# A change to a kernel

A Trainium2 kernel in raw Bass. Each change is traced through the code before it is run; then its result is given, and at the end why.

## The inputs

From the reference program:

~~~python
kernel_name = 'mk_xattn_ffn_d2_seqx_r8_b5e570'
~~~

The reference program's inputs, by name, type and shape:

~~~text
x: float32 [8, 256, 128]
ctx_768: float32 [8, 256, 96]
mask_BxS2_bk0: bool [8, 256]
L0_xattn_ln_x_g: float32 [96]
L0_xattn_ln_x_b: float32 [96]
L0_xattn_ln_l_g: float32 [128]
L0_xattn_ln_l_b: float32 [128]
L0_xattn_qn_g: float32 [64]
L0_xattn_kn_g: float32 [64]
L0_xattn_Wq: float32 [128, 128]
L0_xattn_Wkv: float32 [256, 96]
L0_xattn_Wlkv: float32 [256, 128]
L0_xattn_Wo: float32 [128, 128]
L0_xattn_bo: float32 [128]
L0_ffn_wqkv: float32 [2, 128, 1536]
L0_ffn_q_scale: float32 [2, 64]
L0_ffn_k_scale: float32 [2, 64]
L0_ffn_wo: float32 [2, 512, 128]
L0_ffn_ln_g: float32 [2, 128]
L0_ffn_ln_b: float32 [2, 128]
L0_ffn_w1: float32 [2, 128, 682]
L0_ffn_b1: float32 [2, 682]
L0_ffn_w2: float32 [2, 341, 128]
L0_ffn_b2: float32 [2, 128]
L1_xattn_Wq: float32 [128, 512]
L1_xattn_Wk: float32 [96, 512]
L1_xattn_Wv: float32 [96, 512]
L1_xattn_Wo: float32 [512, 128]
L1_xattn_bo: float32 [128]
L1_ffn_clip_x: float32 [1]
L1_ffn_clip_down: float32 [1]
L1_ffn_w_gate: float32 [352, 128]
L1_ffn_w_up: float32 [352, 128]
L1_ffn_w_down: float32 [128, 352]
~~~

## The kernel

This version passes the check below. Parts that the changes do not touch are left out, as marked.

~~~python
from contextlib import ExitStack
import numpy as np
import concourse.bass as bass
from concourse import mybir
from concourse.alu_op_type import AluOpType as ALU
ACT = mybir.ActivationFunctionType
AXX = mybir.AxisListType.X
F32 = mybir.dt.float32
BF16 = mybir.dt.bfloat16
U8 = mybir.dt.uint8
U32 = mybir.dt.uint32
P = 128
B, S, D, DC = 8, 256, 128, 96
T = B * S // P
DH = 64
HA = 2
H = 8
INNER = H * DH
WINDOW = 64
HID = int(D * 4 * 2 / 3)
# ... lines 21 to 26 stand in the diff
N_CONST = 10
A_LOADS = 13
QCH = [(0, 128), (128, 128), (256, IQ - 256)]
# ... lines 30 to 37 stand in the diff
TAIL = {k: [n for s in v for n in s if n[0].isupper()] for k, v in PIECES.items()}
PER_BATCH = {k: len(FRONT[k]) + len(TAIL[k]) for k in PIECES}
assert all(len(FRONT[k]) % 2 == 0 and len(TAIL[k]) % 2 == 0 for k in PIECES)
UNIT_BASE = {"A": 0, "B": B * UNITS["A"], "C": B * UNITS["A"] + DEPTH * B * UNITS["B"]}
PIECE_BASE = {"A": 0, "B": B * PER_BATCH["A"], "C": B * (PER_BATCH["A"] + DEPTH * PER_BATCH["B"])}
def unit_base(ph, layer):
    return UNIT_BASE[ph] + layer * (B * UNITS["B"]) if ph == "B" else UNIT_BASE[ph]
def piece_turn(ph, layer, where, b, name):
    half = PIECE_BASE[ph] // 2
    if ph == "B":
        half = layer * (B * PER_BATCH["B"] // 2) + half
    nf, n = len(FRONT[ph]), PER_BATCH[ph]
    if where == "front":
        at, names = 0, FRONT[ph]
    elif where == "first":
        at, names = nf, FRONT[ph]
    elif where == "tail":
        at, names = B * n - len(TAIL[ph]), TAIL[ph]
    else:
        at = 2 * nf - n
        names = TAIL[ph] if where == "last" else [m for s in PIECES[ph] for m in s]
        half = b * (n // 2) + half
    k = names.index(name)
    return k % 2, half + (at + k - k % 2) // 2
def pieces_before(ph, layer, where, b):
    half = PIECE_BASE[ph] // 2
    if ph == "B":
        half = layer * (B * PER_BATCH["B"] // 2) + half
    if where == "first":
        return half + len(FRONT[ph]) // 2
    return b * (PER_BATCH[ph] // 2) + half + (2 * len(FRONT[ph]) - PER_BATCH[ph]) // 2
def pieces_of(ph, slot, where):
    return [n for n in PIECES[ph][slot]
            if (where != "first" or n[0].islower()) and (where != "last" or n[0].isupper())]
def unit(ph, s):
    if ph == "A":
# ... lines 74 to 81 left out
def over_batches(eng, body):
    body(0, 0, "first")
    with eng.Fori(0, (B - 2) // 2) as i:
        body(i * 2 + 1, 1, "mid")
        body(i * 2 + 2, 0, "mid")
# ... lines 87 to 90 left out
def program(nc, t_in, out):
    sems = {}
    def sem(name):
        if name not in sems:
            sems[name] = ctx.enter_context(nc.semaphore(name))
        return sems[name]
    def wait_apart(eng, *waits):
        for which, value in waits:
            eng.wait_ge(which, value)
        eng.sem_inc(sem("apart"), 1)
    with ExitStack() as ctx:
        def sb(name, shape, dt=F32):
            return ctx.enter_context(nc.sbuf_tensor(name, shape, dt))
        PS = ctx.enter_context(nc.psum_tensor("PS", [P, 8, 512], F32))
        SB, TB, OB, FB = 0, 2, 4, 6
        x = sb("x", [P, T, D])
        y = sb("y", [P, T, D])
        xy = sb("xy", [P, T, D])
        big = sb("big", [P, 3 * T * P])
        hq = big[:].rearrange("p (c t) -> p c t", c=3)
        lat = big[:, 0:T * D].rearrange("p (t d) -> p t d", t=T)
        qT = big[:, T * D:T * D + 8 * S].rearrange("p (a c s) -> p a c s", a=2, c=4)
        kT = big[:, T * D + 8 * S:T * D + 16 * S].rearrange("p (a c s) -> p a c s", a=2, c=4)
        hh2 = big[:, 0:3 * 512].rearrange("p (c t) -> p c t", c=3)
        ctxs = sb("ctxs", [P, T, DC])
        ctxT = sb("ctxT", [DC, B, S])
        mv = sb("mv", [P, T, 2])
        rstd = sb("rstd", [P, T])
        mvl = sb("mvl", [P, T, 2])
        rstdl = sb("rstdl", [P, T])
        mvc = sb("mvc", [P, T, 2])
        rstdc = sb("rstdc", [P, T])
        bst = sb("bst", [P, T, 6])
        bst2 = sb("bst2", [P, T, 6])
        ltmp = sb("ltmp", [P, T])
        neghalf = sb("neghalf", [P, T])
# ... lines 127 to 204 left out
        wsc = sb("wsc", [P, 8])
        winv = sb("winv", [P, 8])
        gus = sb("gus", [P, 8])
        diag = sb("diag", [P, P])
        dsc = sb("dsc", [P, D])
        qt = sb("qt", [P, 2, 512])
        zqb = sb("zqb", [P, 512], BF16)
        zqT = sb("zqT", [P, 512], BF16)
        hqb = sb("hqb", [P, 3, 512], BF16)
        am = sb("am", [P, T])
        am2 = sb("am2", [P, 12])
        sc = sb("sc", [P, 16])
        clips = sb("clips", [P, 2])
        yout = sb("yout", [P, 2, 4, D])
        qTf, kTf = qT.rearrange("p a c s -> p a (c s)"), kT.rearrange("p a c s -> p a (c s)")
        def psb(k):
            return PS[:, k, :].bitcast(BF16)
        full, free = [sem("piece_full0"), sem("piece_full1")], [sem("piece_free0"), sem("piece_free1")]
        def scores_at(ph, s, n=None):
            return PS[:, SB + s % 2, 0:n or 512]
        def probs(ph, s):
            if ph == "B" and s >= 2:
                return pz[:, s % 2, :, WINDOW:S], pz[:, s % 2].rearrange("p n k -> p (n k)")
            return pb[:, s % 2, :], pb[:, s % 2, :]
        block = ctx.enter_context(nc.Block())
        @block.sync
        def _(sp):
            def load(dst, src, name):
                sp.dma_start(dst, src).then_inc(sem(name), 16)
            def row(a):
# ... lines 235 to 242 stand in the diff
            load(wcA[:], t_in["WkvT"], "ld_A")
            load(woA[:], t_in["WoT"], "ld_A")
            load(boA[:], row(t_in["L0_xattn_bo"]).broadcast_to([P, D]), "ld_A")
            load(colA[:, 0:1], col(t_in["L0_xattn_ln_l_g"]), "ld_A")
            load(colA[:, 1:2], col(t_in["L0_xattn_ln_l_b"]), "ld_A")
            load(colA[0:DC, 2:3], col(t_in["L0_xattn_ln_x_g"]), "ld_A")
            load(colA[0:DC, 3:4], col(t_in["L0_xattn_ln_x_b"]), "ld_A")
# ... lines 250 to 255 stand in the diff
            load(shift_m[:], t_in["shift_m"], "ld_B0")
            load(carry_m[:], t_in["carry_m"], "ld_B0")
            def load_wo(dst, src, name):
                for m in range(2):
                    for r in range(2):
                        pair = src[(4 * m + 2 * r) * DH:(4 * m + 2 * r + 2) * DH]
                        load(dst[r * DH:(r + 1) * DH, 2 * m:2 * m + 2], pair.rearrange("(e d) n -> d e n", e=2), name)
            def later_loads():
                load(ctxT[:], t_in["ctxT"], "ld_C")
                load(wqC[:], t_in["L1_xattn_Wq"], "ld_C")
                load(wkC[:], t_in["L1_xattn_Wk"], "ld_C")
                load(wvC[:], t_in["L1_xattn_Wv"], "ld_C")
                load_wo(woC, t_in["L1_xattn_Wo"], "ld_C")
                load(boC[:], row(t_in["L1_xattn_bo"]).broadcast_to([P, D]), "ld_C")
                sp.wait_ge(sem("const"), N_CONST)
                for k, name in enumerate(("L1_ffn_w_gate", "L1_ffn_w_up")):
                    load(wgu[:, k, 0:2, :], t_in[name][0:256].rearrange("(c p) n -> p c n", p=P), "ld_D")
                    load(wgu[0:IQ - 256, k, 2, :], t_in[name][256:IQ], "ld_D")
                load(wdn[:], t_in["L1_ffn_w_down"], "ld_D")
                load(clips[:, 0:1], t_in["L1_ffn_clip_x"].rearrange("(o n) -> o n", o=1).broadcast_to([P, 1]), "ld_D")
                load(clips[:, 1:2], t_in["L1_ffn_clip_down"].rearrange("(o n) -> o n", o=1).broadcast_to([P, 1]), "ld_D")
            def attention_weights(layer):
                load(wqkv[:], t_in["L0_ffn_wqkv"][layer], "ld_wqkv")
                load_wo(woB, t_in["L0_ffn_wo"][layer], "ld_wqkv")
                load(qkg[:, 0, :], t_in["L0_ffn_q_scale"][layer:layer + 1, :].broadcast_to([P, DH]), "ld_wqkv")
                load(qkg[:, 1, :], t_in["L0_ffn_k_scale"][layer:layer + 1, :].broadcast_to([P, DH]), "ld_wqkv")
            def ffn_weights(layer):
                load(w1[:], t_in["L0_ffn_w1"][layer], "ld_w12")
                load(w2[:, 0:2, :], t_in["L0_ffn_w2"][layer, 0:256].rearrange("(c p) n -> p c n", p=P), "ld_w12")
                load(w2[0:HID - 256, 2, :], t_in["L0_ffn_w2"][layer, 256:HID], "ld_w12")
                for g in range(2):
                    for c, (c0, m) in enumerate(HCH):
# ... lines 288 to 299 left out
                attention_weights(layer)
                sp.wait_ge(sem("y_ready"), layer * B + B)
                ffn_weights(layer)
            with sp.Fori(0, 4) as g:
                sp.wait_ge(sem("y_out"), g + 1)
                sp.dma_start(out[bass.ds(g * 2, 2)].rearrange("b (j p) d -> p (b j) d", p=P),
                             x[:, bass.ds(g * 4, 4), :]).then_inc(sem("stored"), 16)
            sp.wait_ge(sem("stored"), 4 * 16)
        @block.gpsimd
        def _(pool):
            tt, ts = nc.gpsimd.tensor_tensor, nc.gpsimd.tensor_scalar
            for m in (ident, identb, ones, onesb, neghalf):
                nc.gpsimd.memset(m[:], 0.0 if m is ident or m is identb else -0.5 if m is neghalf else 1.0) \
                    .then_inc(sem("const0"), 1)
            pool.wait_ge(sem("const0"), 5)
            for m in (ident, identb):
                nc.gpsimd.affine_select(out=m[:], in_=m[:], compare_op=ALU.not_equal, fill=1.0, base=0,
                                        pattern=[[-1, P]], channel_multiplier=1).then_inc(sem("const"), 1)
            nc.gpsimd.memset(negr[:], -ROUND).then_inc(sem("const"), 1)
            nc.gpsimd.memset(wgu[:, :, 2, :], 1.0).then_inc(sem("const"), 1)
            nc.gpsimd.memset(am2[:], 0.0).then_inc(sem("const"), 1)
            for p in range(2):
                nc.gpsimd.memset(VA[:, p, :, :, DH:VW], 1.0).then_inc(sem("const"), 1)
            nc.gpsimd.memset(pz[:], 0.0).then_inc(sem("const"), 1)
            nc.gpsimd.memset(maskb[:], 0.0).then_inc(sem("const"), 1)
            nc.gpsimd.memset(hB[:], 0.0).then_inc(sem("const"), 1)
            def rsqrt(dst, src, tmp, lift, op, tmp_sem, nth, scale=None):
                if scale is None:
                    ts(tmp, src, lift, None, op).then_inc(sem(tmp_sem), 1)
                else:
                    ts(tmp, src, scale, lift, ALU.mult, op).then_inc(sem(tmp_sem), 1)
# ... lines 331 to 343 stand in the diff
                tt(zx[:], x[:, bass.ds(b * 2, 2), :], mvt[:, 0:2, 0:1].broadcast_to([P, 2, D]), ALU.subtract) \
                    .then_inc(sem(ph + "_xc"), 1)
                rsqrt(rt[:, 0:2], mvt[:, 0:2, 1], ltmp[:, 0:2], 1e-5, ALU.add, ph + "_xtmp", b + 1).then_inc(sem(ph + "_xr"), 1)
                wait_apart(pool,
                           (sem(ph + "_xr"), b + 1),
                           (sem(ph + "_xc"), b + 1))
                tt(y[:, bass.ds(b * 2, 2), :], zx[:], rt[:, 0:2].unsqueeze(2).broadcast_to([P, 2, D]), ALU.mult) \
                    .then_inc(sem("y_ready" if ph == "A" else "C_z"), 1)
            def a_norm(f, p, k):
                wait_apart(pool,
                           (sem("A_ss"), f * 3 + k + 1))
                rsqrt(rsA[:, k, :], ssA[:, k, :], rtmp[:, 0:4], 1e-16, ALU.max, "A_tmp", f * 3 + k + 1,
                      1.0 / DH).then_inc(sem("A_rs"), 1)
                wait_apart(pool,
                           (sem("A_rs"), f * 3 + k + 1),
                           (sem("A_raw"), f * 3 + k + 1))
                raw = qkr[:, k, D:2 * D] if k < 2 else kcr[:].rearrange("p j d -> p (j d)")
                r = rsA[:, k, 2:4] if k < 2 else rsA[:, k, :]
                n = raw.shape[1] // DH
                rawh = raw.rearrange("p (n d) -> p n d", n=n)
                if k < 2:
                    ts(rq[:, p, k, :], rsA[:, k, 0:2], DH ** -0.5, None, ALU.mult).then_inc(sem("A_rq"), 1)
                tt(rawh, rawh, r.unsqueeze(2).broadcast_to([P, n, DH]), ALU.mult).then_inc(sem("A_kn"), 1)
            def a_front(f, p, ks):
                for k in ks:
                    a_norm(f, p, k)
            def make_bands():
                pool.wait_ge(sem("ld_band"), 2 * 16)
                nc.gpsimd.tensor_copy(band_a[:], gel[:, 0, :]).then_inc(sem("bands"), 1)
                nc.gpsimd.tensor_copy(band_b[:], gel[:, 1, 0:384]).then_inc(sem("bands"), 1)
# ... lines 374 to 381 stand in the diff
            next_input("A", B - 1)
            with pool.Fori(0, DEPTH) as layer:
                def b_copy(f, where, b):
                    wait_apart(pool,
                               (sem("y_ready"), layer * B + f + 1))
                    nc.gpsimd.tensor_copy(hn[:], y[:, bass.ds(f * 2, 2), :]).then_inc(sem("B_yf"), 1)
                def b_norm(f, fp, m, where, b):
                    nth = layer * (4 * B) + f * 4 + m + 1
                    j, is_q = m // 2, m % 2
                    k, turn = piece_turn("B", layer, where, b, "%s%d" % ("kq"[is_q], j))
                    wait_apart(pool,
                               (free[k], turn + 1))
                    tt(rot[:, m, :], rot[:, m, :], rsin[:, is_q, :], ALU.add).then_inc(sem("B_sum"), 1)
                    wait_apart(pool,
                               (sem("B_ss"), nth))
                    dst = rsq[:, fp, j, :] if is_q else rs[:]
                    rsqrt(dst, ss[:, m, :], btmp[:, is_q, :], 1e-24, ALU.max, "B_tmp", nth).then_inc(sem("B_rs"), 1)
                    if not is_q:
                        wait_apart(pool,
                                   (sem("B_sum"), nth),
                                   (sem("B_rs"), nth))
                        r3 = rot[:, m, :].rearrange("p (h d) -> p h d", h=H)
                        tt(r3, r3, rs[:].unsqueeze(2).broadcast_to([P, H, DH]), ALU.mult).then_inc(sem("B_rot"), 1)
                def b_front(f, fp, where, b):
                    b_copy(f, where, b)
                    for m in range(4):
                        b_norm(f, fp, m, where, b)
                b_front(0, 0, "front", 0)
                def b_body(b, p, where):
                    if where != "last":
                        b_front(b + 1, 1 - p, where, b)
# ... lines 413 to 418 left out
                def f_rstd(g):
                    wait_apart(pool,
                               (sem("F_hst"), layer * 4 + g + 1))
                    rsqrt(rs[:, 0:4], mvh[:, :, 1], rtmp[:, 0:4], 1e-5, ALU.add, "F_tmp",
# ... lines 423 to 428 left out
            def c_rstd(f):
                wait_apart(pool,
                           (sem("C_yst"), f + 1))
                rsqrt(rstd[:, 0:2], mvl[:, 0:2, 1], rtmp[:, 0:2], 1e-5, ALU.add, "C_ytmp", f + 1).then_inc(sem("C_yr"), 1)
            def c_copy(f, where, b):
                wait_apart(pool,
                           (sem("ld_C"), 9 * 16))
                if where != "front":
                    pool.wait_ge(sem("s_ready"), b * UNITS["C"] + UNIT_BASE["C"] + 1)
# ... lines 438 to 440 left out
            def c_body(b, p, where):
# ... lines 442 to 444 left out
                if where != "first":
                    next_input("C", b - 1)
            over_batches(pool, c_body)
            next_input("C", B - 1)
# ... lines 449 to 454 left out
            for g in range(4):
                pool.wait_ge(sem("D_yo"), g + 1)
                xb = x[:, g * 4:g * 4 + 4, :]
                tt(xb, yout[:, g % 2], xb, ALU.add).then_inc(sem("y_out"), 1)
        @block.tensor
        def _(pe):
# ... lines 461 to 465 left out
            def scores(ph, u, s, b, p, layer, where):
                j, heads, k0, nk = unit(ph, s)
# ... lines 468 to 471 left out
                if ph == "A":
# ... lines 473 to 476 left out
                for n, h in enumerate(heads):
                    lo = h % 2 * DH
                    if ph == "A":
                        q, k = qTf[lo:lo + DH, p, j * P:(j + 1) * P], kTf[lo:lo + DH, p, 0:2 * S]
                    else:
                        q = qT[lo:lo + DH, p, h // 2, j * P:(j + 1) * P]
                        k = kT[lo:lo + DH, p, h // 2, k0:k0 + nk]
                    i = mm(bank[:, n * nk:(n + 1) * nk], q, k, start=(ph == "C"),
                           stop=(ph == "C" or n == len(heads) - 1))
                i.then_inc(sem("s_ready"), 1)
            def turn_probs(ph, u, s):
                if ph == "A":
# ... lines 489 to 491 left out
                src = probs(ph, s)[1]
                for k in range(4):
                    i = tr(PS[:, TB + s % 2, k * P:(k + 1) * P], src[:, k * P:(k + 1) * P], ident[:])
                i.then_inc(sem("t_ready"), 1)
            def sum_values(ph, u, s, p):
# ... lines 497 to 499 left out
                if ph == "A":
# ... lines 501 to 513 left out
            def make_piece(ph, layer, where, b, name, p=0):
# ... lines 515 to 523 left out
                elif name[0] == "W":
                    if ph == "A":
# ... lines 526 to 534 left out
                elif ph == "A":
# ... lines 536 to 541 left out
                    elif name[:3] == "lat":
# ... lines 543 to 557 left out
                elif ph == "B":
# ... lines 559 to 562 left out
                    elif name[:-1] in ("q", "k", "v"):
                        read("t0")
                        read("t1")
# ... lines 566 to 575 left out
                else:
# ... lines 577 to 580 left out
                    elif name[0] == "q":
                        read("t0")
                        read("t1")
                        for n, c in enumerate((0, 1) if name == "q01" else (2, 3)):
                            i = mm(ps[:, n * S:(n + 1) * S], wqC[:, c * P:(c + 1) * P], hT[:, 0:S], start=True, stop=True)
                    elif name[0] == "k":
                        for n, c in enumerate((0, 1) if name == "k01" else (2, 3)):
# ... lines 588 to 593 left out
            def attention(ph, layer):
                base, n = unit_base(ph, layer), UNITS[ph]
                if ph != "A":
# ... lines 597 to 600 left out
                def body(b, p, where):
                    for s in range(n):
                        u = b * n + s + base
                        s2, p2 = (s - 2, p) if s >= 2 else (n + s - 2, 1 - p)
                        lag = s >= 2 or where != "first"
# ... lines 606 to 608 left out
                        if lag and ph == "A":
# ... lines 610 to 612 left out
                        if lag and ph != "A":
# ... lines 614 to 624 left out
            attention("A", 0)
            pe.wait_ge(sem("ld_B0"), 3 * 16)
            pe.wait_ge(sem("bands"), 2)
            with pe.Fori(0, DEPTH) as layer:
# ... lines 629 to 632 left out
                    pe.wait_ge(sem(name), unit_base("B", layer) + B * UNITS["B"])
# ... lines 634 to 645 left out
                def f_up(g):
                    for c, (c0, m) in enumerate(HCH):
# ... lines 648 to 652 left out
                def f_down(g):
# ... lines 654 to 656 left out
                    for j in range(4):
                        for c, (c0, m) in enumerate(HCH):
# ... lines 659 to 676 left out
            attention("C", 0)
            for name in ("exp_done", "pT_ready", "o_done"):
                pe.wait_ge(sem(name), UNIT_BASE["C"] + B * UNITS["C"])
            for k in range(2):
                pe.wait_ge(free[k], (PIECE_BASE["C"] + B * PER_BATCH["C"]) // 2)
            pe.wait_ge(sem("D_wq"), 1)
            for k in range(2):
                for c, (c0, m) in enumerate(QCH):
                    tr(psb(k)[:, c0:c0 + m], wqb[0:m, k, c, :], identb[0:m, 0:m])
            for c, (c0, m) in enumerate(QCH):
# ... lines 687 to 693 left out
            def d_up(g):
                pe.wait_ge(sem("D_zT"), g + 1)
                for c, (c0, m) in enumerate(QCH):
# ... lines 697 to 707 left out
            def d_down(g, first=False):
                pe.wait_ge(sem("D_hq"), g + 1)
                if not first:
                    pe.wait_ge(sem("D_yo"), g)
                for j in range(4):
                    for c, (c0, m) in enumerate(QCH):
# ... lines 714 to 720 left out
        def _(act):
# ... lines 722 to 726 left out
            def exps(ph, u, s, b, p):
                j, heads, k0, nk = unit(ph, s)
                act.wait_ge(sem("nb_ready"), u + 1)
                bank, dst = PS[:, SB + s % 2, :], probs(ph, s)[0]
                if ph == "A":
                    i = af(dst, bank, ACT.Exp, bias=nb[:, s % 2, 0:1], scale=rq[:, p, j, s % 2:s % 2 + 1])
                else:
                    if ph == "B" and s < 2:
                        dst = dst.rearrange("p (n k) -> p n k", n=len(heads))
                    elif ph == "C":
                        dst = dst.rearrange("p (n k) -> p n k", n=2)
                    for n in range(len(heads)):
                        by = rsq[:, p, j, heads[n]:heads[n] + 1] if ph == "B" else DH ** -0.5
                        i = af(dst[:, n, :], bank[:, n * nk:(n + 1) * nk], ACT.Exp, bias=nb[:, s % 2, n:n + 1],
                               scale=by, accum_out=den[:, s % 2, n:n + 1])
                i.then_inc(sem("exp_done"), 1)
            def read_piece(ph, layer, where, b, name, p):
# ... lines 744 to 752 left out
                elif ph == "A" and name == "t":
# ... lines 754 to 756 left out
                elif ph == "A" and name == "qk":
                    af(qTf[:, fp, 0:S], ps[:, 0:S], ACT.Identity, scale=colA[:, 6:7])
                    af(kTf[:, fp, S:2 * S], ps[:, S:2 * S], ACT.Copy).then_inc(done, 1)
                elif ph == "A" and name == "kc":
                    af(kTf[:, fp, 0:S], ps[:, 0:S], ACT.Copy).then_inc(done, 1)
                elif ph == "A":
# ... lines 763 to 780 left out
                elif ph == "B" and name in ("q0", "q1", "k0", "k1"):
# ... lines 782 to 787 left out
                elif name[1] == "t":
                    dst = qT if name[0] == "q" else kT
                    af(dst[:, fp, :, j * P:(j + 1) * P], ps.rearrange("p (c n) -> p c n", c=4), ACT.Copy).then_inc(done, 1)
                else:
                    dst, c = qT if name[0] == "q" else kT, int(name[1])
                    af(dst[:, fp, c:c + 2, :], ps.rearrange("p (c n) -> p c n", c=2), ACT.Copy).then_inc(done, 1)
# ... lines 794 to 796 left out
            def attention(ph, layer):
# ... lines 798 to 800 left out
                def body(b, p, where):
                    for s in range(n):
                        u = b * n + s + base
                        if ph != "A" and (s >= 2 or where != "first"):
# ... lines 805 to 809 left out
                if ph != "A":
# ... lines 811 to 817 left out
            attention("A", 0)
            with act.Fori(0, DEPTH) as layer:
# ... lines 820 to 824 left out
                def f_gelu(g):
                    for c, (c0, m) in enumerate(HCH):
# ... lines 827 to 832 left out
                        f_copy(g + 1)
            attention("C", 0)
            act.wait_ge(sem("ld_D"), 7 * 16)
            af(sc[:, 2:4], clips[:], ACT.Exp, scale=-1.0).then_inc(sem("D_e"), 1)
            act.wait_ge(sem("D_scale"), 1)
            def d_copy(g):
                act.wait_ge(sem("D_T"), g + 1)
                af(zqT[:], psb(6)[:, 0:512], ACT.Copy).then_inc(sem("D_zT"), 1)
            d_copy(0)
            for g in range(4):
                for c, (c0, m) in enumerate(QCH):
                    act.wait_ge(sem("D_up"), g * 3 + c + 1)
                    if g >= 1:
                        act.wait_ge(sem("D_h"), g * 3 + c - 2)
                    af(gel[0:m, c, :], PS[0:m, c, :], ACT.Silu, scale=gus[0:m, c:c + 1]).then_inc(sem("D_gate"), 1)
                if g < 3:
                    d_copy(g + 1)
            def d_integers(g, first=False):
                act.wait_ge(sem("D_hr"), g + 1)
                if not first:
                    act.wait_ge(sem("D_down"), g)
                af(hqb[:], hh[:], ACT.Identity, bias=negr[:, 0:1]).then_inc(sem("D_hq"), 1)
            d_integers(0, True)
            with act.Fori(1, 4) as g:
                d_integers(g)
        @block.vector
        def _(dve):
            tt, ts, stt = nc.vector.tensor_tensor, nc.vector.tensor_scalar, nc.vector.scalar_tensor_tensor
            red = nc.vector.tensor_reduce
            def then(instruction, name, value, step=1):
                which = sem(name) if isinstance(name, str) else name
# ... lines 864 to 895 stand in the diff
            dve.wait_ge(sem("ln_rstd"), 3)
            def piece(ph, layer, where, b, name):
                k, turn = piece_turn(ph, layer, where, b, name)
                dve.wait_ge(full[k], turn + 1)
                return PS[:, FB + k, :], free[k], turn
            def maxima(ph, u, s, b, p):
                j, heads, k0, nk = unit(ph, s)
                nh = len(heads)
                dve.wait_ge(sem("s_ready"), u + 1)
                m = mx[:, s % 2, 0:nh]
                red(m, PS[:, SB + s % 2, 0:nh * nk].rearrange("p (n k) -> p n k", n=nh), AXX, ALU.max) \
                    .then_inc(sem("mx_ready"), 1)
                dve.wait_ge(sem("mx_ready"), u + 1)
                if ph == "A":
                    i = stt(nb[:, s % 2, 0:1], m, -1.0, rq[:, p, j, s % 2:s % 2 + 1], ALU.mult, ALU.mult)
                elif ph == "B":
                    r = rsq[:, p, j, heads[0]:heads[-1] + 1:2]
                    i = stt(nb[:, s % 2, 0:nh], m, -1.0, r, ALU.mult, ALU.mult)
                else:
                    i = ts(nb[:, s % 2, 0:nh], m, -(DH ** -0.5), None, ALU.mult)
                i.then_inc(sem("nb_ready"), 1)
            def scale_probs(ph, u, s):
                _, heads, _, nk = unit(ph, s)
                nh = len(heads)
                dve.wait_ge(sem("exp_done"), u + 1)
                r = rden[:, s % 2, 0:nh]
                nc.vector.reciprocal(r, den[:, s % 2, 0:nh]).then_inc(sem("rden"), 1)
                dve.wait_ge(sem("rden"), u + 1)
                e = probs(ph, s)[0]
                if ph == "C" or s < 2:
                    e = e.rearrange("p (n k) -> p n k", n=nh)
                if nh == 4:
                    i = tt(e, e, r.unsqueeze(2).broadcast_to([P, nh, nk]), ALU.mult)
                else:
                    for n in range(nh):
                        i = ts(e[:, n, :], e[:, n, :], rden[:, s % 2, n:n + 1], None, ALU.mult)
                i.then_inc(sem("p_scaled"), 1)
            def read_outputs(ph, u, s, p):
                j, heads, _, _ = unit(ph, s)
                dve.wait_ge(sem("o_ready"), u + 1)
                if ph == "A":
# ... lines 937 to 939 left out
                    i = ts(oA[:, p, j, heads[0] * DH:(heads[0] + 1) * DH], po[:, 0:DH], r, None, ALU.mult)
                else:
                    for n, c in enumerate(chunks_of(ph, s)):
# ... lines 943 to 948 left out
            def front_norm(ph, f):
                if ph == "C":
                    dve.wait_ge(sem("C_yst"), f + 1)
                    dve.wait_ge(sem("C_yr"), f + 1)
                for j in range(2):
                    if ph == "A":
                        ts(hn[:, j, :], lat[:, f * 2 + j, :], mvl[:, f * 2 + j, 0:1], rstdl[:, bass.ds(f * 2 + j, 1)],
                           ALU.subtract, ALU.mult)
                        i = ts(xn[:, j, :], ctxs[:, f * 2 + j, :], mvc[:, f * 2 + j, 0:1],
                               rstdc[:, bass.ds(f * 2 + j, 1)], ALU.subtract, ALU.mult)
                    else:
                        i = ts(hn[:, j, :], xy[:, f * 2 + j, :], mvl[:, j, 0:1], rstd[:, j:j + 1], ALU.subtract, ALU.mult)
                i.then_inc(sem(ph + "_hn"), 1)
            def c_sum(f):
                xb, yb, xyb = (a[:, bass.ds(f * 2, 2), :] for a in (x, y, xy))
                then(tt(xyb, xb, yb, ALU.add), "C_xy", f + 1)
                for j in range(2):
                    i = nc.vector.bn_stats(bst[:, j, :], xy[:, f * 2 + j, :])
                then(i, "C_ybn", f + 1)
                for j in range(2):
                    i = nc.vector.bn_aggr(mvl[:, j, :], bst[:, j, :])
                i.then_inc(sem("C_yst"), 1)
            def new_tokens(ph, nth, tiles):
                for j in range(2):
                    i = nc.vector.bn_stats(bstf[:, j, :], x[:, tiles + j, :])
                then(i, ph + "_bn", nth)
                if not isinstance(nth, int) or nth > 1:
                    wait_apart(dve,
                               (sem("y_ready" if ph == "A" else "C_z"), nth - 1))
                for j in range(2):
                    i = nc.vector.bn_aggr(mvt[:, j, :], bstf[:, j, :])
                i.then_inc(sem(ph + "_xst"), 1)
            def read_piece(ph, layer, where, b, name):
                f = 0 if where == "front" else b + 1
                bt = b - 1
                if ph == "A" and name in ("lat0", "lat1", "ctx"):
                    k = ("lat0", "lat1", "ctx").index(name)
                    dve.wait_ge(sem("A_sq"), f * 3 + k + 1)
                    red(ssA[:, k, :], sq[:, 0:4 * DH].rearrange("p (n d) -> p n d", n=4), AXX, ALU.add) \
                        .then_inc(sem("A_ss"), 1)
                elif ph == "A" and name == "W":
                    ps, done, turn = piece(ph, layer, where, b, name)
                    xb = x[:, bass.ds(bt * 2, 2), :]
                    then(tt(xb, ps[:, 0:S].rearrange("p (j d) -> p j d", j=2), xb, ALU.add), done, turn + 1)
                    then(tt(xb, xb, boA[:].unsqueeze(1).broadcast_to([P, 2, D]), ALU.add), "A_x", b)
                    new_tokens("A", b, bt * 2)
                elif ph == "B" and name in ("q0", "q1", "k0", "k1"):
# ... lines 996 to 1002 left out
                    tt(rot[:, m, :].rearrange("p (h d) -> p h d", h=H), ps.rearrange("p (h d) -> p h d", h=H),
                       c.unsqueeze(1).broadcast_to([P, H, DH]), ALU.mult)
                    if where != "front" or m >= 2:
                        dve.wait_ge(sem("B_sum"), nth - 2)
                    tt(rsin[:, m % 2, :].rearrange("p (h two d) -> p h two d", two=2, d=DH // 2), p4[:, :, ::-1, :],
                       sn.rearrange("p (two d) -> p two d", two=2).unsqueeze(1).broadcast_to([P, H, 2, DH // 2]),
                       ALU.mult).then_inc(done, 1)
                    red(ss[:, m, :], sq[:].rearrange("p (h d) -> p h d", h=H), AXX, ALU.add).then_inc(sem("B_ss"), 1)
                elif ph != "A" and name[0] == "W":
                    j = int(name[1])
                    ps, done, turn = piece(ph, layer, where, b, name)
                    if ph == "B":
                        tt(y[:, bt * 2 + j, :], ps[:, 0:D], y[:, bt * 2 + j, :], ALU.add).then_inc(done, 1)
                    else:
                        xt = x[:, bt * 2 + j, :]
                        then(tt(xt, ps[:, 0:D], xy[:, bt * 2 + j, :], ALU.add), done, turn + 1)
                        tt(xt, xt, boC[:], ALU.add).then_inc(sem("C_x"), 1)
                        if j == 1:
                            wait_apart(dve,
                                       (sem("C_x"), b * 2))
                            new_tokens("C", b, bt * 2)
            def magnitudes(t0, t1):
                dve.wait_ge(sem("C_z"), t1 // 2)
                red(am[:, t0:t1], y[:, t0:t1, :], AXX, ALU.max, apply_absolute_value=True).then_inc(sem("C_am"), 1)
            wg6, wq6 = wgu[:].rearrange("p k c d -> p (k c) d"), wqb[:].rearrange("p k c d -> p (k c) d")
            def quantise_weights(step):
                if step == 0:
                    dve.wait_ge(sem("ld_D"), 7 * 16)
                    red(wsc[:, 0:6], wg6, AXX, ALU.max, apply_absolute_value=True)
                    red(wsc[:, 6:7], wdn[:], AXX, ALU.max, apply_absolute_value=True).then_inc(sem("D_s"), 1)
                elif step == 1:
                    dve.wait_ge(sem("D_s"), 1)
                    then(ts(wsc[:, 0:7], wsc[:, 0:7], 1.0 / QMAX, None, ALU.mult), "D_s", 2)
                    nc.vector.reciprocal(winv[:, 0:7], wsc[:, 0:7]).then_inc(sem("D_s"), 1)
                elif step == 2:
                    dve.wait_ge(sem("D_s"), 3)
                    for n in range(6):
                        ts(wg6[:, n, :], wg6[:, n, :], winv[:, n:n + 1], QMAX, ALU.mult, ALU.min)
                    ts(wdn[:], wdn[:], winv[:, 6:7], QMAX, ALU.mult, ALU.min).then_inc(sem("D_s"), 1)
                elif step == 3:
                    dve.wait_ge(sem("D_s"), 4)
                    ts(wg6, wg6, -QMAX - 1.0, ROUND, ALU.max, ALU.add)
                    ts(wdn[:], wdn[:], -QMAX - 1.0, ROUND, ALU.max, ALU.add).then_inc(sem("D_s"), 1)
                elif step == 4:
                    dve.wait_ge(sem("D_s"), 5)
                    ts(wq6, wg6, ROUND, None, ALU.subtract)
                    ts(wdb[:], wdn[:], ROUND, None, ALU.subtract)
                    ts(diag[:], ident[:], wsc[:, 6:7], None, ALU.mult).then_inc(sem("D_wq"), 1)
            def attention(ph, layer):
                base, n = unit_base(ph, layer), UNITS[ph]
                if ph == "C":
                    c_sum(0)
                if ph != "B":
                    front_norm(ph, 0)
# ... lines 1057 to 1062 stand in the diff
                        u = b * n + s + base
                        if s == 0 and ph == "A" and where != "last":
                            front_norm(ph, b + 1)
                        if ph == "A":
                            if s >= 2 or where != "first":
                                copy_probs(u - 2, (s - 2) % n)
                        elif s >= 1 or where != "first":
                            scale_probs(ph, u - 1, (s - 1) % n)
                        maxima(ph, u, s, b, p)
                        if s == 0 and ph == "C" and where != "last":
                            c_sum(b + 1)
                        if s == 1 and ph == "C" and where != "last":
                            front_norm(ph, b + 1)
                        if s >= 3 or where != "first":
# ... lines 1077 to 1082 stand in the diff
                                magnitudes((s - 5) * 4, (s - 4) * 4)
                over_batches(dve, body)
                last = base + B * n
                if ph == "A":
                    copy_probs(last - 2, n - 2)
                else:
                    scale_probs(ph, last - 1, n - 1)
                read_outputs(ph, last - 3, n - 3, 1)
                if ph == "A":
                    copy_probs(last - 1, n - 1)
                read_outputs(ph, last - 2, n - 2, 1)
                read_outputs(ph, last - 1, n - 1, 1)
                for name in TAIL[ph]:
                    read_piece(ph, layer, "tail", B, name)
                if ph == "C":
                    magnitudes(T - 4, T)
            attention("A", 0)
            dve.wait_ge(sem("ld_B0"), 3 * 16)
            with dve.Fori(0, DEPTH) as layer:
                dve.wait_ge(sem("ld_wqkv"), layer * 112 + 112)
                for w in range(2):
                    g1 = qkg[:, w, :].unsqueeze(1).broadcast_to([P, 2, DH])
                    tt(xeff[:, :, 2 * w, :], xpos[:, :, 2 * w, :], g1, ALU.mult)
                    halves = qkg[:, w, :].rearrange("p (two d) -> p two d", two=2)[:, ::-1, :]
                    for j in range(2):
                        i = tt(xeff[:, j, 2 * w + 1, :].rearrange("p (two d) -> p two d", two=2),
                               xpos[:, j, 2 * w + 1, :].rearrange("p (two d) -> p two d", two=2), halves, ALU.mult)
                then(i, "xeff", layer + 1)
                attention("B", layer)
                dve.wait_ge(sem("ld_w12"), layer * (12 * 16) + 12 * 16)
                def f_front(g):
# ... lines 1114 to 1119 left out
                    for j in range(4):
                        i = nc.vector.bn_stats(bstf[:, j, :], hs[:, j, :])
                    then(i, "F_bn", nth)
                    for j in range(4):
                        i = nc.vector.bn_aggr(mvh[:, j, :], bstf[:, j, :])
                    i.then_inc(sem("F_hst"), 1)
                def f_apply(g):
# ... lines 1127 to 1129 left out
                    for j in range(4):
                        i = ts(hs[:, j, :], hs[:, j, :], mvh[:, j, 0:1], rs[:, j:j + 1], ALU.subtract, ALU.mult)
                    i.then_inc(sem("F_hn"), 1)
                def f_gate(g, c):
                    c0, m = HCH[c]
                    dve.wait_ge(sem("F_gel"), layer * 12 + g * 3 + c + 1)
                    stt(hhs[g % 2][0:m, c, :], PS[0:m, c, :], b1[0:m, 0, c:c + 1], gel[0:m, c, :], ALU.add, ALU.mult) \
                        .then_inc(sem("F_hh"), 1)
                def f_residual(g):
# ... lines 1139 to 1142 left out
                    then(tt(yb, PS[:, 7, :].rearrange("p (j d) -> p j d", j=4), yb, ALU.add), "F_y0", nth)
                    tt(yb, yb, b2[:].unsqueeze(1).broadcast_to([P, 4, D]), ALU.add).then_inc(sem("y_ready"), 2)
# ... lines 1145 to 1159 left out
            attention("C", 0)
            def scale_of(c, k, nth):
                dve.wait_ge(sem("D_all"), k + 1)
                dve.wait_ge(sem("D_e"), 1)
                then(ts(sc[:, c + 4:c + 5], sc[:, 2 + k:3 + k], 1.0, None, ALU.add), "D_s", nth)
                then(nc.vector.reciprocal(sc[:, c + 5:c + 6], sc[:, c + 4:c + 5]), "D_s", nth + 1)
                then(stt(sc[:, c + 6:c + 7], sc[:, c + 1:c + 2], 1.0 / QMAX, sc[:, c + 5:c + 6], ALU.mult, ALU.mult),
                     "D_s", nth + 2)
                then(nc.vector.reciprocal(sc[:, c + 7:c + 8], sc[:, c + 6:c + 7]), "D_s", nth + 3)
# ... lines 1169 to 1177 left out
            ts(gus[:, 0:6], wsc[:, 0:6], sc[:, 6:7], None, ALU.mult).then_inc(sem("D_scale"), 1)
            dve.wait_ge(sem("D_scale"), 1)
            def d_quant(g):
                zt = y[:, g * 4:g * 4 + 4, :]
                q3 = qt[:].rearrange("p k (j d) -> p k j d", j=4)
                then(ts(q3[:, 0], zt, sc[:, 7:8], QMAX, ALU.mult, ALU.min), "D_q0", g + 1)
                then(ts(qt[:, 1, :], qt[:, 0, :], -QMAX - 1.0, ROUND, ALU.max, ALU.add), "D_q1", g + 1)
                if g >= 1:
                    dve.wait_ge(sem("D_T"), g)
                ts(zqb[:], qt[:, 1, :], ROUND, None, ALU.subtract).then_inc(sem("D_zq"), 1)
            def d_gate(g):
# ... lines 1189 to 1193 left out
                for c, (c0, m) in enumerate(QCH):
                    dve.wait_ge(sem("D_gate"), g * 3 + c + 1)
                    stt(hq[0:m, c, g * 512:(g + 1) * 512], PS[0:m, 3 + c, :], gus[0:m, 3 + c:4 + c], gel[0:m, c, :],
                        ALU.mult, ALU.mult).then_inc(sem("D_h"), 1)
# ... lines 1198 to 1209 left out
            then(ts(dsc[:], dsc[:], sc[:, 14:15], None, ALU.mult), "D_s", 14)
            def d_round(g):
                if g >= 1:
                    dve.wait_ge(sem("D_hq"), g)
                then(ts(hh[:], hq[:, :, g * 512:(g + 1) * 512], sc[:, 15:16], QMAX, ALU.mult, ALU.min), "D_h1", g + 1)
                ts(hh[:], hh[:], -QMAX - 1.0, ROUND, ALU.max, ALU.add).then_inc(sem("D_hr"), 1)
            def d_out(g):
# ... lines 1217 to 1219 left out
                tt(yout[:, g % 2], PS[:, 7, :].rearrange("p (j d) -> p j d", j=4),
                   dsc[:].unsqueeze(1).broadcast_to([P, 4, D]), ALU.mult).then_inc(sem("D_yo"), 1)
# ... lines 1222 to 1249 left out
def kernel(**inputs):
# ... lines 1251 to 1256 left out
    arrays["WqT"], arrays["WkvT"] = a["L0_xattn_Wq"].T, a["L0_xattn_Wkv"].T
    arrays["WlkvT"], arrays["WoT"] = a["L0_xattn_Wlkv"].T, a["L0_xattn_Wo"].T
    arrays["ctxT"] = a["ctx_768"].transpose(2, 0, 1)
# ... lines 1260 to 1262 left out
    t_in = {k: nc.dram_tensor("in_" + k, v.shape, mybir.dt.from_np(v.dtype), kind="ExternalInput").ap()
            for k, v in arrays.items()}
# ... lines 1265 to 1268 left out
~~~

## The check

Each version is built for the chip and then run in the instruction-level simulator with its race detector on. The run must end, and the outputs must be finite and agree with the reference within bounds. A version can fail by a data race, a semaphore race, a deadlock, NaN or inf, wrong values, a read of memory that it has not written, or a refusal by the build. The simulator fills memory that was never written with NaN and refuses most reads of bytes that still belong to an earlier tile.

## Change 1, to the kernel above

~~~diff
--- before.py
+++ after.py
@@ -21,6 +21,7 @@
 DEPTH = 2
 IQ = 352
 QMAX = 127.0
+LN_PARTS = [(0, 4), (4, T)]
 BIG = 1e28
 ROUND = 1.5 * 2.0 ** 23
 HCH = [(0, 128), (128, 128), (256, HID - 256)]
@@ -30,8 +31,8 @@
 VW = DH + 1
 PIECES = {
     "A": [["t"], ["lat0", "lat1"], ["ctx", "O"], ["W", "qk", "kc"]],
-    "B": [["t0", "t1"], ["k0", "q0"], ["k1", "v0"], ["q1", "W0"], ["v1", "W1", "kt0", "qt0"], ["qt1", "kt1"]],
-    "C": [["k01"], ["t0", "t1"], ["q01"], ["q23", "W0"], ["k23"], ["W1"], ["v0"], ["v1"]],
+    "B": [["t0", "t1"], ["k0", "q0"], ["k1", "v0"], ["q1", "W0"], ["v1", "kt0", "W1", "qt0"], ["kt1", "qt1"]],
+    "C": [["k01"], ["t0", "t1"], ["q01"], ["W0"], ["q23"], ["k23", "W1"], ["v0"], ["v1"]],
 }
 UNITS = {k: len(v) for k, v in PIECES.items()}
 FRONT = {k: [n for s in v for n in s if n[0].islower()] for k, v in PIECES.items()}
@@ -235,8 +236,11 @@
                 return a.rearrange("(o n) -> o n", o=1)
             def col(a):
                 return a.rearrange("(n o) -> n o", o=1)
-            load(x[:], t_in["x"].rearrange("b (j p) d -> p (b j) d", p=P), "ld_x")
-            load(ctxs[:], t_in["ctx_768"].rearrange("b (j p) d -> p (b j) d", p=P), "ld_ctx")
+            def load_tokens(part):
+                lo, hi = LN_PARTS[part]
+                for dst, name in ((x, "x"), (ctxs, "ctx_768")):
+                    load(dst[:, lo:hi], t_in[name][lo // 2:hi // 2].rearrange("b (j p) d -> p (b j) d", p=P), "ld_tokens%d" % part)
+            load_tokens(0)
             load(mask8[:], t_in["mask"], "ld_mask")
             load(wqlA[:, 0:D], t_in["WqT"], "ld_A")
             load(wqlA[:, D:3 * D], t_in["WlkvT"], "ld_A")
@@ -250,6 +254,7 @@
             for h in range(HA):
                 load(colA[h * DH:(h + 1) * DH, 4:5], col(t_in["L0_xattn_qn_g"]), "ld_A")
                 load(colA[h * DH:(h + 1) * DH, 5:6], col(t_in["L0_xattn_kn_g"]), "ld_A")
+            load_tokens(1)
             load(gel[:, 0, :], t_in["band_a"], "ld_band")
             load(gel[:, 1, 0:384], t_in["band_b"], "ld_band")
             load(xpos[:], t_in["xpos"].rearrange("(j p) k d -> p j k d", p=P), "ld_B0")
@@ -331,13 +336,17 @@
                 wait_apart(pool,
                            (sem(tmp_sem), nth))
                 return tt(dst, tmp, neghalf[:, 0:tmp.shape[1]], ALU.pow)
-            pool.wait_ge(sem("ln_stats"), 1)
-            rsqrt(rstd[:], mv[:, :, 1], ltmp[:], 1e-5, ALU.add, "ln_tmp", 1).then_inc(sem("ln_rstd"), 1)
-            pool.wait_ge(sem("ln_rstd"), 1)
-            rsqrt(rstdc[:], mvc[:, :, 1], ltmp[:], 1e-5, ALU.add, "ln_tmp", 2).then_inc(sem("ln_rstd"), 1)
-            pool.wait_ge(sem("ln_rstd"), 2)
-            pool.wait_ge(sem("ln_stats"), 2)
-            rsqrt(rstdl[:], mvl[:, :, 1], ltmp[:], 1e-5, ALU.add, "ln_tmp", 3).then_inc(sem("ln_rstd"), 1)
+            def ln_rstd(part, stage):
+                lo, hi = LN_PARTS[part]
+                n = part * 3 + stage * 2
+                pool.wait_ge(sem("ln_stats"), part * 2 + stage + 1)
+                for k, (dst, src) in enumerate(([(rstd, mv), (rstdc, mvc)], [(rstdl, mvl)])[stage]):
+                    if n + k:
+                        pool.wait_ge(sem("ln_rstd"), n + k)
+                    rsqrt(dst[:, lo:hi], src[:, lo:hi, 1], ltmp[:, 0:hi - lo], 1e-5, ALU.add, "ln_tmp", n + k + 1) \
+                        .then_inc(sem("ln_rstd"), 1)
+            ln_rstd(0, 0)
+            ln_rstd(0, 1)
             def next_input(ph, b):
                 wait_apart(pool,
                            (sem(ph + "_xst"), b + 1))
@@ -374,8 +383,13 @@
             a_front(0, 0, (0, 1, 2))
             make_bands()
             def a_body(b, p, where):
+                if where == "first":
+                    ln_rstd(1, 0)
                 if where != "last":
                     a_front(b + 1, 1 - p, (0, 1, 2))
+                if where == "first":
+                    ln_rstd(1, 1)
+                    pool.wait_ge(sem("ln_rstd"), 6)
                 if where != "first":
                     next_input("A", b - 1)
             over_batches(pool, a_body)
@@ -864,32 +878,36 @@
                 instruction.then_inc(which, step)
                 wait_apart(dve,
                            (which, value))
+            def ln_stats(part):
+                lo, hi = LN_PARTS[part]
+                dve.wait_ge(sem("ld_tokens%d" % part), 2 * 16)
+                for t in range(lo, hi):
+                    nc.vector.bn_stats(bst[:, t, :], x[:, t, :])
+                    i = nc.vector.bn_stats(bst2[:, t, :], ctxs[:, t, :])
+                then(i, "ln_bn", part * 3 + 1)
+                for t in range(lo, hi):
+                    nc.vector.bn_aggr(mv[:, t, :], bst[:, t, :])
+                    i = nc.vector.bn_aggr(mvc[:, t, :], bst2[:, t, :])
+                i.then_inc(sem("ln_stats"), 1)
+            def ln_latents(part):
+                lo, hi = LN_PARTS[part]
+                dve.wait_ge(sem("ln_stats"), part * 2 + 1)
+                dve.wait_ge(sem("ln_rstd"), part * 3 + 1)
+                for t in range(lo, hi):
+                    i = ts(lat[:, t, :], x[:, t, :], mv[:, t, 0:1], rstd[:, t:t + 1], ALU.subtract, ALU.mult)
+                then(i, "ln_bn", part * 3 + 2)
+                for t in range(lo, hi):
+                    i = nc.vector.bn_stats(bst[:, t, :], lat[:, t, :])
+                then(i, "ln_bn", part * 3 + 3)
+                for t in range(lo, hi):
+                    i = nc.vector.bn_aggr(mvl[:, t, :], bst[:, t, :])
+                i.then_inc(sem("ln_stats"), 1)
+            ln_stats(0)
             dve.wait_ge(sem("ld_mask"), 16)
             dve.wait_ge(sem("const"), N_CONST)
             ts(maskb[0:1, :, 0:S], mask8[0:1, :].bitcast(U8).rearrange("p (b k) -> p b k", b=B), BIG, -BIG, ALU.mult, ALU.add) \
                 .then_inc(sem("masked"), 1)
-            dve.wait_ge(sem("ld_x"), 16)
-            for t in range(T):
-                i = nc.vector.bn_stats(bst[:, t, :], x[:, t, :])
-            dve.wait_ge(sem("ld_ctx"), 16)
-            for t in range(T):
-                i = nc.vector.bn_stats(bst2[:, t, :], ctxs[:, t, :])
-            then(i, "ln_bn", 1)
-            for t in range(T):
-                nc.vector.bn_aggr(mv[:, t, :], bst[:, t, :])
-                i = nc.vector.bn_aggr(mvc[:, t, :], bst2[:, t, :])
-            i.then_inc(sem("ln_stats"), 1)
-            dve.wait_ge(sem("ln_stats"), 1)
-            dve.wait_ge(sem("ln_rstd"), 1)
-            for t in range(T):
-                i = ts(lat[:, t, :], x[:, t, :], mv[:, t, 0:1], rstd[:, t:t + 1], ALU.subtract, ALU.mult)
-            then(i, "ln_bn", 2)
-            for t in range(T):
-                i = nc.vector.bn_stats(bst[:, t, :], lat[:, t, :])
-            then(i, "ln_bn", 3)
-            for t in range(T):
-                i = nc.vector.bn_aggr(mvl[:, t, :], bst[:, t, :])
-            i.then_inc(sem("ln_stats"), 1)
+            ln_latents(0)
             dve.wait_ge(sem("ld_A"), A_LOADS * 16)
             tt(colA[:, 6:7], colA[:, 4:5], colA[:, 5:6], ALU.mult).then_inc(sem("gains"), 1)
             dve.wait_ge(sem("ln_stats"), 2)
@@ -1057,6 +1075,9 @@
                 for name in FRONT[ph]:
                     read_piece(ph, layer, "front", 0, name)
                 def body(b, p, where):
+                    if ph == "A" and where == "mid" and p:
+                        dve.wait_ge(sem("ln_stats"), 4)
+                        dve.wait_ge(sem("ln_rstd"), 6)
                     if ph == "B":
                         dve.wait_ge(sem("B_rs"), layer * (4 * B) + b * 4 + 4)
                     for s in range(n):
@@ -1077,6 +1098,10 @@
                             read_outputs(ph, u - 3, (s - 3) % n, p if s >= 3 else 1 - p)
                         for name in pieces_of(ph, s, where):
                             read_piece(ph, layer, where, b, name)
+                        if ph == "A" and where == "first" and s == 0:
+                            ln_stats(1)
+                        if ph == "A" and where == "first" and s == 2:
+                            ln_latents(1)
                         if ph == "C" and where == "last":
                             quantise_weights(s)
                             if s >= 5:
~~~

### Trace

1. Hunks in order.
 - `LN_PARTS = [(0, 4), (4, T)]`: tile ranges 0..3 and 4..15.
 - `PIECES`: in B, `kt0` moves ahead of `W1` and `kt1` ahead of `qt1`. In C, `W0` stands alone in slot 3, `q23` is in slot 4, and `k23` moves to slot 5 before `W1`. These touch banks 6 and 7, `piece_full*` and `piece_free*`.
 - SP: `ld_x` and `ld_ctx` become `ld_tokens0` and `ld_tokens1`; part 1 is queued after the `ld_A` loads.
 - Pool: `ln_rstd(part, stage)` touches `rstd`, `rstdc`, `rstdl`, `ltmp`, `ln_tmp`, `ln_rstd`; part 1 moves inside the first `a_body`.
 - Vector: `ln_stats` and `ln_latents` touch `bst`, `bst2`, `mv`, `mvc`, `mvl`, `lat`, `ln_bn`, `ln_stats`; part 1 moves inside the first A body. New waits stand in the mid bodies with `p` = 1.

2. Piece counts. B: `FRONT` holds t0,t1,k0,q0,k1,v0,q1,v1,kt0,qt0,kt1,qt1 (12), `TAIL` holds 2, over 6 slots. C: `FRONT` holds k01,t0,t1,q01,q23,k23,v0,v1 (8), `TAIL` 2, over 8 slots. Both slot counts equal the old ones, the evenness assert holds, and all bases stay.

3. Can a turn now name the wrong bank? Mid B order gives parities t0 0, t1 1, k0 0, q0 1, k1 0, v0 1, q1 0, W0 1, v1 0, kt0 1, W1 0, qt0 1, kt1 0, qt1 1. Each of the shown users computes `k, turn` by `names.index(name)`, including Pool's `b_norm`, so they agree. C mid order is k01, t0, t1, q01, W0, q23, k23, W1, v0, v1: five per bank. Before batch 1 of C there are 8 front plus 8 first pieces, 8 per bank; `pieces_before` gives `half + 5 + (16 - 10)//2`, which is 8 above the base. The count still covers every earlier piece.

4. Does the new order put a use before its data? W0 and W1 keep slots 3 and 5 in C, and W0 slot 3 and W1 slot 4 in B. Vector reads the last outputs of the previous batch at s = 2 through `u - 3`, before both. `q23` uses `hT`, filled from slot 1 and not replaced until the next batch's t0. The ACT copies go to `fp`, the other half of `qT` and `kT`, and the slot delay is within one body. In B, `kt1` needs k1's scaled `rot`, and `qt1` needs q1's sum. The PE waits inside `make_piece` are left out. Since qt1 formerly preceded kt1, its own requirement could not have come from kt1; kt1 needs the scaling event.

5. Could `rot[:, 3, :]` be overwritten before the now-last qt1 has read it? The vector engine reads a later `full` turn first, set by a later matmul. The Trainium skill's TensorE page states that matmuls complete in program order, so that increment also covers the earlier transposes. Closed. The ordering of the two engines on a piece bank likewise rests on full and free turns.

6. Loads. Each `ld_tokens` semaphore gets two DMAs of 16, and Vector waits for `2 * 16`. No intermediate value is used, which matches the warning on shared DMA semaphores. Part 0 loads batches 0..1 into tiles 0..3; part 1 loads batches 2..7 into 4..15. The ranges are disjoint and cover all 16 tiles. SP reaches `load_tokens(1)` without a printed wait before it. `A_LOADS` stays 13, since tokens have their own names.

7. Part 0 by hand. Vector: `ln_bn` 1, `ln_stats` 1. Pool: waits 1, writes `rstd[:, 0:4]` with `ln_tmp` 1 and `ln_rstd` 1; waits 1, writes `rstdc` with `ln_tmp` 2 and `ln_rstd` 2. Vector `ln_latents(0)` waits 1 and 1, gives `ln_bn` 2 and 3, `ln_stats` 2. Pool stage 1 has n = 2: waits `ln_stats` 2 and `ln_rstd` 2, then gives `ln_tmp` 3 and `ln_rstd` 3. Vector's kept waits at 2 and 3 cover exactly this. `front_norm("A", 0)` reads tiles 0,1 and batch 0's `front_norm` reads tiles 2,3, all part 0.

8. Part 1, deadlock question. Pool enters the first `a_body` and waits `ln_stats` 3. Vector gives 3 after slot 0 of batch 0. That slot needs `front_norm(1)`, the first maxima, and scales from `a_front(0)`, already issued by Pool; piece `t` is read by ACT. Nothing there needs `a_front(1)`. Pool then gives `ln_rstd` 4 and 5 with `ln_tmp` 4 and 5, and enters `a_front(1)`, needing `A_ss` 4, 5, 6. Vector gives those from lat0, lat1 in slot 1 and ctx in slot 2, before `ln_latents(1)`. The latter waits `ln_stats` 3 and `ln_rstd` 4, both reached, then gives `ln_bn` 5, 6 and `ln_stats` 4. Pool finishes the front, waits `ln_stats` 4 and `ln_rstd` 5, and gives `ln_tmp` 6 and `ln_rstd` 6. Slot 3's qk and kc need Pool's `A_kn`, which precedes that wait. No cycle appears.

9. First use of part 1: body b = 1, mid, p = 1, reads tiles 4,5 in `front_norm(2)`. `ln_stats` 4 and `ln_rstd` 6 are waited just before. Body 2 follows on the same queue; bodies 3 and 5 repeat satisfied waits. Body 7 is last and has no front.

10. Is scratch reused too soon? `ltmp` is written for `ln_rstd(1, 0)` after `ln_rstd` 3, then after 4 and 5. `next_input("A", 0)` writes `ltmp[:, 0:2]` after the explicit wait at 6. In `ln_latents(1)`, `bst` is rewritten after `ln_stats` 3, which marks the aggregation that read it. `new_tokens` uses `bstf` and `mvt`, other buffers. Twelve columns fit in `ltmp` and `neghalf`.

11. Does anything alter `x` before part 1 statistics? The W piece first adds into tiles 0,1 in body 1, after all part 1 work in body 0. `lat` fills `big[:, 0:T*D]`; `qT` starts at `T*D`, so late writes to `lat` do not meet attention operands. No buffer grows, and operands keep the kinds of the removed lines.

12. The fault candidates all close on printed lines. The riskiest new access is `front_norm(2)` reading late `lat`, `rstdl` and `rstdc`, closed by `dve.wait_ge(sem("ln_stats"), 4)` and `dve.wait_ge(sem("ln_rstd"), 6)`. The remaining doubt is in omitted lines: a leftover wait on `ld_x`, or a hidden wait tied to the old piece order. The forecast is a pass.

Verdict before the run: it passes the check (chance of passing: 84 in 100).

### Result

The version passed the check.

## Why change 1 passed

A near version failed with a semaphore race:

~~~text
SemaphoreRace: SP (I-68) increments semaphore 104:ld_tokens from 32 to 48 and is not ordered after DVE (I-4493)'s wait for it >= 32, which can be met by SP (I-52) (incremented it to 16), SP (I-53) (incremented it to 32) and also by SP (I-53) (incremented it to 32) and this update: on hardware the wait may pass after either.
~~~

From that version to this one:

~~~diff
--- before.py
+++ after.py
@@ -240,5 +240,5 @@
                 lo, hi = LN_PARTS[part]
                 for dst, name in ((x, "x"), (ctxs, "ctx_768")):
-                    load(dst[:, lo:hi], t_in[name][lo // 2:hi // 2].rearrange("b (j p) d -> p (b j) d", p=P), "ld_tokens")
+                    load(dst[:, lo:hi], t_in[name][lo // 2:hi // 2].rearrange("b (j p) d -> p (b j) d", p=P), "ld_tokens%d" % part)
             load_tokens(0)
             load(mask8[:], t_in["mask"], "ld_mask")
@@ -881,5 +881,5 @@
             def ln_stats(part):
                 lo, hi = LN_PARTS[part]
-                dve.wait_ge(sem("ld_tokens"), (part + 1) * 2 * 16)
+                dve.wait_ge(sem("ld_tokens%d" % part), 2 * 16)
                 for t in range(lo, hi):
                     nc.vector.bn_stats(bst[:, t, :], x[:, t, :])
~~~

The easiest place to break was the token load, which now comes in two parts on one queue. `load_tokens(0)` and `load_tokens(1)` each issue two DMAs of 16. SP has no printed wait between them, so all four can be in flight when the vector engine waits.

The line that keeps this right is the name `"ld_tokens%d" % part`, with `dve.wait_ge(sem("ld_tokens%d" % part), 2 * 16)`. Each semaphore has a total of 32, so reaching 32 needs both of its loads in full.

The near version used one `ld_tokens` and waited for `(part + 1) * 2 * 16`, which is 32 for part 0. Its message names SP (I-52) and (I-53), the two part 0 loads, and SP (I-68), likely the first part 1 load, going from 32 to 48. That update could help meet the wait for 32 before part 0 has landed.

The deciding rule is in the message, and the Trainium skill's DMA page gives the mechanism: DMAs sharing a semaphore can fill each other's count through early engine completions. Harm on a chip is not run here.

The later chain also holds: `dve.wait_ge(sem("ln_stats"), 4)` and `dve.wait_ge(sem("ln_rstd"), 6)` stand before `front_norm` reads tiles 4 and 5.

The trace in hindsight. The forecast was right. Step 6 decided it: two DMAs of 16 per semaphore, a wait for 32, and no intermediate value used. That is the point on which the near version failed. Steps 7 to 9 recount correctly: `ln_rstd` goes 1 to 6, `ln_stats` 1 to 4, `ln_bn` 1 to 6, and the first use of part 1 is batch 2's tiles 4 and 5.



Steps 4 and 5 rested on left-out PE and ACT lines, and step 4 also inferred what `kt1` and `qt1` require. Step 8's remark on `A_kn` has its consumer wait unprinted. The pass settles, for the simulator, the doubts of step 12 about a leftover `ld_x` wait or a wait tied to the old piece order.

To carry over. When one load is split into parts that may be in flight together, check that each part's wait counts a semaphore which no DMA of another part increments. A wait for the first part's total on a shared semaphore does not prove that the first part has landed, unless the other parts' increments are ordered after that wait or after the first part's increments.
